# Flamingo gated layer in raw Bass: load counts for the attention operand stacks, scratch for the softmax reciprocals, and expert-weight load semaphores

A Trainium2 kernel in raw Bass, reviewed for correctness before it was run.

## The reference

~~~python
import numpy as np
import jax
import jax.numpy as jnp
def _softmax(x, axis=-1):
    return jax.nn.softmax(x, axis=axis)
def _gelu(x):
    return jax.nn.gelu(x, approximate=True)
def _silu(x):
    return jax.nn.silu(x)
def _sigmoid(x):
    return jax.nn.sigmoid(x)
def _layernorm(x, axis=-1, eps=1e-05):
    m = jnp.mean(x, axis=axis, keepdims=True)
    v = jnp.var(x, axis=axis, keepdims=True)
    return (x - m) / jnp.sqrt(v + eps)
def _scatter_add(tgt, idx, src, axis=0):
    return tgt.at[idx].add(src)
def _segment_sum(src, seg, n):
    return jax.ops.segment_sum(src, seg, n)
kernel_name = 'mk_flamingo_gated_d1_seqx_r4_7cbdac'
def setup_inputs(seed: int=0):
    np.random.seed(seed)
    _w = jnp.asarray
    def _rec_inputs():
        import jax
        import jax.numpy as jnp
        _rk = jax.random.key(seed)
        x = -0.0002928 + 1 * jax.random.normal(jax.random.fold_in(_rk, 1), (4, 512, 256), jnp.float32)
        _lenS = 512 - jax.random.randint(jax.random.fold_in(_rk, 7), (4,), 0, max(1, 512 // 4) + 1, jnp.int32)
        _lenS2 = 512 - jax.random.randint(jax.random.fold_in(_rk, 8), (4,), 0, max(1, 512 // 4) + 1, jnp.int32)
        _ctx_512P = jax.random.normal(jax.random.fold_in(_rk, 11), (4, 16, 128), jnp.float32)
        _ctx_512c = jax.random.dirichlet(jax.random.fold_in(_rk, 511), 0.3 * jnp.ones((16,), jnp.float32), (4, 512))
        _ctx_512t = jnp.einsum('bsk,bkd->bsd', _ctx_512c, _ctx_512P)
        _ctx_512t = _ctx_512t * jax.lax.rsqrt(jnp.mean(jnp.square(_ctx_512t)) + 1e-12) * 0.953939
        ctx_512 = 0.00222621 + 0.99962 * (_ctx_512t + 0.3 * jax.random.normal(jax.random.fold_in(_rk, 611), (4, 512, 128), jnp.float32))
        _g = jax.random.normal(jax.random.fold_in(_rk, 9001), (2, 1), jnp.float32)
        _g = jnp.sign(_g) * jnp.maximum(jnp.abs(_g), 1.0) + (_g == 0) * 1.0
        g_xattn = _g[0]
        g_ffn = _g[1]
        return (x, ctx_512, g_xattn, g_ffn)
    x, ctx_512, g_xattn, g_ffn = _rec_inputs()
    def _L0_xattn_setup():
        import jax, jax.numpy as jnp
        import numpy as np
        B, T, TC, C, CC, H = (2, 512, 128, 256, 128, 16)
        D = C // H
        def _heads(t):
            b, l, _ = t.shape
            return t.reshape(b, l, H, D).transpose(0, 2, 1, 3)
        key = jax.random.key(seed)
        ks = jax.random.split(key, 18)
        w = lambda k, i, o: jax.random.normal(k, (i, o), jnp.float32) / np.sqrt(i).astype(np.float32)
        return {'x': jax.random.normal(ks[0], (B, T, C), jnp.float32), 'cross_input': jax.random.normal(ks[1], (B, TC, CC), jnp.float32), 'Wk': w(ks[2], C, C), 'bk': jnp.zeros((C,), jnp.float32), 'Wq': w(ks[3], C, C), 'bq': jnp.zeros((C,), jnp.float32), 'Wv': w(ks[4], C, C), 'bv': jnp.zeros((C,), jnp.float32), 'Wck': w(ks[5], CC, C), 'bck': jnp.zeros((C,), jnp.float32), 'Wcq': w(ks[6], C, C), 'bcq': jnp.zeros((C,), jnp.float32), 'Wcv': w(ks[7], CC, C), 'bcv': jnp.zeros((C,), jnp.float32), 'Wp': w(ks[8], C, C), 'bp': jnp.zeros((C,), jnp.float32)}
    _L0_xattn_all = _L0_xattn_setup()
    _L0_xattn_in = {k: v for k, v in _L0_xattn_all.items() if k in ('Wk', 'bk', 'Wq', 'bq', 'Wv', 'bv', 'Wck', 'bck', 'Wcq', 'bcq', 'Wcv', 'bcv', 'Wp', 'bp')}
    del _L0_xattn_all
    def _L0_ffn_setup():
        import jax, jax.numpy as jnp
        import numpy as np
        HIDDEN = 256
        NUM_EXPERTS = 8
        TOP_K = 2
        key = jax.random.key(seed)
        k_x, k_r, k_w1, k_w2 = jax.random.split(key, 4)
        x = jax.random.normal(k_x, (4, 512, HIDDEN), dtype=jnp.float32)
        router_w = jax.random.normal(k_r, (NUM_EXPERTS, HIDDEN), dtype=jnp.float32) * HIDDEN ** (-0.5)
        w1 = jax.random.normal(k_w1, (NUM_EXPERTS, HIDDEN, 2 * HIDDEN), dtype=jnp.float32) * HIDDEN ** (-0.5)
        w2 = jax.random.normal(k_w2, (NUM_EXPERTS, 2 * HIDDEN, HIDDEN), dtype=jnp.float32) * (2 * HIDDEN) ** (-0.5)
        return {'x': x, 'router_w': router_w, 'w1': w1, 'w2': w2}
    _L0_ffn_all = _L0_ffn_setup()
    _L0_ffn_in = {k: v for k, v in _L0_ffn_all.items() if k in ('router_w', 'w1', 'w2')}
    del _L0_ffn_all
    return {'x': x, 'ctx_512': ctx_512, 'g_xattn': g_xattn, 'g_ffn': g_ffn, 'L0_xattn_Wk': _L0_xattn_in['Wk'], 'L0_xattn_bk': _L0_xattn_in['bk'], 'L0_xattn_Wq': _L0_xattn_in['Wq'], 'L0_xattn_bq': _L0_xattn_in['bq'], 'L0_xattn_Wv': _L0_xattn_in['Wv'], 'L0_xattn_bv': _L0_xattn_in['bv'], 'L0_xattn_Wck': _L0_xattn_in['Wck'], 'L0_xattn_bck': _L0_xattn_in['bck'], 'L0_xattn_Wcq': _L0_xattn_in['Wcq'], 'L0_xattn_bcq': _L0_xattn_in['bcq'], 'L0_xattn_Wcv': _L0_xattn_in['Wcv'], 'L0_xattn_bcv': _L0_xattn_in['bcv'], 'L0_xattn_Wp': _L0_xattn_in['Wp'], 'L0_xattn_bp': _L0_xattn_in['bp'], 'L0_ffn_router_w': _L0_ffn_in['router_w'], 'L0_ffn_w1': _L0_ffn_in['w1'], 'L0_ffn_w2': _L0_ffn_in['w2']}
def reference(x, ctx_512, g_xattn, g_ffn, L0_xattn_Wk, L0_xattn_bk, L0_xattn_Wq, L0_xattn_bq, L0_xattn_Wv, L0_xattn_bv, L0_xattn_Wck, L0_xattn_bck, L0_xattn_Wcq, L0_xattn_bcq, L0_xattn_Wcv, L0_xattn_bcv, L0_xattn_Wp, L0_xattn_bp, L0_ffn_router_w, L0_ffn_w1, L0_ffn_w2):
    import jax
    import jax.numpy as jnp
    def _L0_xattn_ref(x, cross_input, Wk, bk, Wq, bq, Wv, bv, Wck, bck, Wcq, bcq, Wcv, bcv, Wp, bp):
        import jax, jax.numpy as jnp
        import numpy as np
        B, T, TC, C, CC, H = (2, 512, 128, 256, 128, 16)
        D = C // H
        def _heads(t):
            b, l, _ = t.shape
            return t.reshape(b, l, H, D).transpose(0, 2, 1, 3)
        scale = np.float32(1.0 / np.sqrt(D))
        q = _heads(x @ Wq + bq)
        k = _heads(x @ Wk + bk)
        v = _heads(x @ Wv + bv)
        att = jnp.einsum('bhqd,bhkd->bhqk', q, k) * scale
        causal = jnp.tril(jnp.ones((T, T), bool))
        att = jnp.where(causal[None, None], att, -jnp.inf)
        y = jnp.einsum('bhqk,bhkd->bhqd', jax.nn.softmax(att, axis=-1), v)
        qc = _heads(x @ Wcq + bcq)
        kc = _heads(cross_input @ Wck + bck)
        vc = _heads(cross_input @ Wcv + bcv)
        attc = jnp.einsum('bhqd,bhkd->bhqk', qc, kc) * scale
        y = y + jnp.einsum('bhqk,bhkd->bhqd', jax.nn.softmax(attc, axis=-1), vc)
        y = y.transpose(0, 2, 1, 3).reshape(x.shape[0], T, C)
        return y @ Wp + bp
    def _L0_ffn_ref(x, router_w, w1, w2):
        import jax, jax.numpy as jnp
        import numpy as np
        HIDDEN = 256
        NUM_EXPERTS = 8
        TOP_K = 2
        bsz, seq, hidden = x.shape
        tokens = x.reshape(-1, hidden)
        logits = tokens @ router_w.T
        topk_vals, topk_idx = jax.lax.top_k(logits, TOP_K)
        weights = jax.nn.softmax(topk_vals, axis=-1)
        h = jnp.einsum('td,edf->etf', tokens, w1)
        h = jax.nn.gelu(h, approximate=False)
        out_all = jnp.einsum('etf,efd->etd', h, w2)
        out_ted = jnp.transpose(out_all, (1, 0, 2))
        gathered = jnp.take_along_axis(out_ted, topk_idx[:, :, None], axis=1)
        output = jnp.sum(weights[:, :, None] * gathered, axis=1)
        return output.reshape(bsz, seq, hidden)
    x = x + jnp.tanh(g_xattn[0]) * _L0_xattn_ref(_layernorm(x, axis=-1), ctx_512, L0_xattn_Wk, L0_xattn_bk, L0_xattn_Wq, L0_xattn_bq, L0_xattn_Wv, L0_xattn_bv, L0_xattn_Wck, L0_xattn_bck, L0_xattn_Wcq, L0_xattn_bcq, L0_xattn_Wcv, L0_xattn_bcv, L0_xattn_Wp, L0_xattn_bp)
    x = x + jnp.tanh(g_ffn[0]) * _L0_ffn_ref(_layernorm(x, axis=-1), L0_ffn_router_w, L0_ffn_w1, L0_ffn_w2)
    return x
_drawn_inputs = setup_inputs
def setup_inputs(seed=0):
    import zlib
    import numpy as np
    out = dict(_drawn_inputs(seed))
    spreads = {'L0_xattn_bk': (0.0, 0.1),
     'L0_xattn_bq': (0.0, 0.1),
     'L0_xattn_bv': (0.0, 0.1),
     'L0_xattn_bck': (0.0, 0.1),
     'L0_xattn_bcq': (0.0, 0.1),
     'L0_xattn_bcv': (0.0, 0.1),
     'L0_xattn_bp': (0.0, 0.1)}
    factors = {}
    for name, (base, spread) in spreads.items():
        noise = np.random.default_rng([zlib.crc32(name.encode()), seed]).standard_normal(out[name].shape)
        drawn = base * np.exp(spread * noise) if base else spread * noise
        out[name] = jnp.asarray(drawn.astype(out[name].dtype))
    for name, factor in factors.items():
        out[name] = (out[name] * factor).astype(out[name].dtype)
    return out
~~~

## The kernel before

This version failed with a semaphore race:

~~~text
SemaphoreRace: PE (I-3883) waits for semaphore $122 s_stack0 >= 320, which can be met by SP (I-752) (incremented it to 304), SP (I-753) (incremented it to 320) and also by SP (I-768) (incremented it to 560), SP (I-769) (incremented it to 576): on hardware the wait may pass after either.
~~~

Parts that the change does not touch are left out, as marked.

~~~python
from contextlib import ExitStack
import concourse.bass as bass
from concourse import mybir
F32 = mybir.dt.float32
F16 = mybir.dt.float16
BF16 = mybir.dt.bfloat16
U32 = mybir.dt.uint32
ACT = mybir.ActivationFunctionType
ALU = mybir.AluOpType
X = mybir.AxisListType.X
P = 128
EPS = 1e-5
MASKED = -1e30
def flamingo_layer(nc, x, ctx_512, g_xattn, g_ffn, Wk, bk, Wq, bq, Wv, bv, Wck, bck, Wcq, bcq,
                   Wcv, bcv, Wp, bp, router_w, w1, w2, out):
    B, T, C = x.shape
    S, CC = ctx_512.shape[1:]
    H = 16
    D = C // H
    TT = T // P
    KT = C // P
    G = H // 4
    NE, _, F = w1.shape
    FT = F // P
    SCALE = 0.25
    assert D == 16 and SCALE == float(D) ** -0.5 and T == S == 512 and C == 256 and CC == P and F == 512
    CQ, CK, CCQ, CV, CP, CCK, CCV = 0, 2, 4, 6, 8, 10, 11
    NCH = 12
    PROJ = [(CQ, KT), (CK, KT), (CCQ, KT), (CCK, 1)]
    NPT = len(PROJ) * KT
    NPJ = NPT + TT
    proj_dram = nc.dram_tensor("proj_dram", [B, 4, 2, C, T], F16).ap()
    v_dram = nc.dram_tensor("v_dram", [B, TT, P, 2, H * 32], F32).ap()
    x1_dram = nc.dram_tensor("x1_dram", [B, TT, P, C], F32).ap()
    x2t_dram = nc.dram_tensor("x2t_dram", [B, 2, C, T], F16).ap()
    gate_dram = nc.dram_tensor("gate_dram", [B, P, TT * NE], F32).ap()
# ... lines 37 to 39 left out
    with ExitStack() as whole:
        def sem(name):
            return whole.enter_context(nc.semaphore(name))
        def wait(eng, s, value):
            if not (isinstance(value, int) and value <= 0):
                eng.wait_ge(s, value)
        bank = whole.enter_context(nc.psum_tensor("bank", [P, 8, 512], F32))
        ident = whole.enter_context(nc.sbuf_tensor("ident", [P, P], F32))
        ident_bf = whole.enter_context(nc.sbuf_tensor("ident_bf", [P, P], BF16))
        future = whole.enter_context(nc.sbuf_tensor("future", [P, P], BF16))
        w_hi = whole.enter_context(nc.sbuf_tensor("w_hi", [P, NCH, C], F16))
        w_lo = whole.enter_context(nc.sbuf_tensor("w_lo", [P, NCH, C], F16))
        tanh_g = whole.enter_context(nc.sbuf_tensor("tanh_g", [P, 2], F32))
        tick = whole.enter_context(nc.sbuf_tensor("tick", [P, 1], F32))
        pool_tick = whole.enter_context(nc.sbuf_tensor("pool_tick", [P, 1], F32))
        half_neg = whole.enter_context(nc.sbuf_tensor("half_neg", [P, TT], F32))
# ... lines 56 to 76 left out
        with ExitStack() as phase:
            def sb(name, shape, dt):
                return phase.enter_context(nc.sbuf_tensor(name, shape, dt))
# ... lines 80 to 263 left out
        NM = 26
        PER_STEP = NM + 3
        FINISH = 4
        MT_CROSS = [("cross", j, q) for j in range(4) for q in range(TT)]
        MT_SELF = [("self3", j, 0) for j in range(4)] + [("self02", j, 0) for j in range(4)] + \
                  [("self1", 0, 0), ("self1", 2, 0)]
        MAX_TILES = MT_CROSS + MT_SELF
        assert len(MAX_TILES) == NM
        def step_tiles(g, first, last):
            cuts = [3, 7, 10, 14, 18, 22, 26, 26] if g else [3, 7, 10, 13, 17, 21, 26, 26]
            units, at = [], 0
            for u in range(8):
                tiles = []
                if u == 2 and not (g == 0 and first):
                    tiles.append(("turn_cross", g - 1, 0))
                if g == 0 and not first and u == 3:
                    tiles += [("turn_y", 0, 0), ("turn_y", 1, 0)]
# ... lines 281 to 286 left out
                    tiles.append(("turn_self", g, 0))
                    if not (last and g == G - 1):
                        tiles.append(("turn_max", g + 1, 0))
                units.append(tiles)
            return units
        FIRST_BATCH = NM + 1 + G * PER_STEP - 1
        PER_BATCH = G * PER_STEP + FINISH
        assert FIRST_BATCH % 2 == 0 and PER_BATCH % 2 == 0
        def ring_index(b, n):
            if isinstance(b, int) and b == 0:
                return NM + 1 + n, 4 + (NM + 1 + n) % 2
            return b * PER_BATCH + (FIRST_BATCH - PER_BATCH + n), 4 + n % 2
        def turned(b, g, half, last):
            tile = ("turn_cross", g, 0) if half else ("turn_self", g, 0)
            n = 0
            for k in range(G):
                for tiles in step_tiles(k, isinstance(b, int) and b == 0, last):
                    for one in tiles:
                        n += 1
                        if one == tile:
                            return ring_index(b, n)[0]
            tile = (tile[0], g % G, 0)
            step = [one for tiles in step_tiles(G - 1, False, False) for one in tiles]
            return ring_index(b, step.index(tile) + 1 - len(step))[0]
        s_zeroed = sem("s_zeroed")
        s_stack = [sem(f"s_stack{g}") for g in range(G)]
        s_scores = sem("s_scores")
        s_exp = sem("s_exp")
        s_causal = sem("s_causal")
        s_pv = sem("s_pv")
        s_oout = sem("s_oout")
        s_full = sem("s_full")
        s_free = sem("s_free")
        s_link = sem("s_link")
        s_maxrow = sem("s_maxrow")
        s_xa = sem("s_xa")
        s_x1out = sem("s_x1out")
        s_tbp = sem("s_tbp")
        s_ones = sem("s_ones")
        LOADS = 10
        with ExitStack() as phase:
            def sb(name, shape, dt):
                return phase.enter_context(nc.sbuf_tensor(name, shape, dt))
            q_st = sb("q_st", [P, G, 2, 4, T], F16)
            k_st = sb("k_st", [P, G, 2, 4, T], F16)
            v_st = sb("v_st", [P, G, 2, TT, 4 * 32], F32)
            probs = sb("probs", [P, 4, 4, T], F32)
            o_sb = sb("o_sb", [P, 2, T], F32)
            negmax = sb("negmax", [P, TT, 8], F32)
            maxrow = sb("maxrow", [8, T], F16)
            ones_row = sb("ones_row", [1, T], F16)
            rec = sb("rec", [P, TT, 4], F32)
            part = sb("part", [P, TT, 4, D], F32)
            y = sb("y", [P, TT, C], F32)
            yt_hi = sb("yt_hi", [P, KT, T], F16)
            yt_lo = sb("yt_lo", [P, KT, T], F16)
            xa = sb("xa", [P, TT, C], F32)
            x1 = sb("x1", [P, TT, C], F32)
            tbp = sb("tbp", [P, C], F32)
            block = phase.enter_context(nc.Block())
            @block.sync
            def _(sp):
                def load_group(b, g):
                    rows = slice(g * 64, (g + 1) * 64)
                    for n, (dst, which) in enumerate(((q_st, 0), (q_st, 2))):
                        for half in range(2):
                            for rep in range(2):
                                r = 32 * half + 16 * rep
                                sp.dma_start(dst[r:r + 16, g, n], proj_dram[b, which, half, rows, :].rearrange(
                                    "(j d) n -> d j n", d=D)).then_inc(s_stack[g], 16)
                    for n, (dst, which) in enumerate(((k_st, 1), (k_st, 3))):
                        for rep in range(2):
                            for half in range(2):
                                r = 32 * rep + 16 * half
                                sp.dma_start(dst[r:r + 16, g, n], proj_dram[b, which, half, rows, :].rearrange(
                                    "(j d) n -> d j n", d=D)).then_inc(s_stack[g], 16)
                    for n in range(2):
                        sp.dma_start(v_st[:, g, n], v_dram[b, :, :, n, g * 128:(g + 1) * 128].rearrange(
                            "t p e -> p t e")).then_inc(s_stack[g], 16)
                def max_rows(step, g, ring):
                    sp.wait_ge(s_free, ring + 1)
                    for n in range(2):
                        sp.dma_start(q_st[127:128, g, n], maxrow[4 * n:4 * n + 4, :]).then_inc(s_maxrow, 16)
                sp.wait_ge(s_ones, 1)
                for g in range(G):
                    load_group(0, g)
                sp.dma_start(tbp[:], bp.partition_broadcast(P)).then_inc(s_tbp, 16)
                sp.wait_ge(s_zeroed, 2)
                for g in range(G):
                    for n in range(2):
                        for j in range(4):
# ... lines 378 to 428 left out
            def _(act):
                def out_of_bank(b, g, half, last=False):
                    act.wait_ge(s_pv, b * 32 + g * 8 + 4 * half + 4)
                    if not (isinstance(b, int) and b == 0 and g == 0):
                        act.wait_ge(s_full, turned(b, g - 1, half, last))
                    act.activation(o_sb[:, half, :], bank[:, 6 + half, :], ACT.Copy).then_inc(s_oout, 1)
# ... lines 435 to 441 left out
                                act.activation(probs[:, u % 4, 2 * pair:2 * pair + 2, 0:n],
                                               bank[:, 2 * pair:2 * pair + 2, 0:n], ACT.Exp).then_inc(s_exp, 1)
                            if u == 1 and not (first and g == 0):
                                out_of_bank(b, g - 1, 1, last)
                            if u == 5:
                                out_of_bank(b, g, 0, last)
                batch(0, True, False)
                with act.Fori(1, B - 1) as b:
                    batch(b, False, False)
                batch(B - 1, False, True)
                out_of_bank(B - 1, G - 1, 1, True)
            @block.vector
            def _(dve):
                links = [0]
                dve.memset(k_st[64:128].bitcast(F32), 0.0).then_inc(s_zeroed, 1)
                dve.wait_ge(s_tbp, 16)
                dve.tensor_scalar(tbp[:], tbp[:], tanh_g[:, 0:1], None, ALU.mult).then_inc(s_tbp, 1)
                dve.wait_ge(s_tbp, 17)
                def consume(b, n, tile, step, link):
                    kind, a, q = tile
                    ring, at = ring_index(b, n) if n is not None else step
                    dve.wait_ge(s_full, ring + 1)
                    bk_ = bank[:, at, :]
                    if kind == "cross":
                        ins = dve.tensor_reduce(negmax[:, q, 4 + a:5 + a], bk_, X, ALU.max, negate=True)
                    elif kind == "self3":
                        ins = dve.tensor_reduce(negmax[:, 3, a:a + 1], bk_, X, ALU.max, negate=True)
                    elif kind == "self02":
                        dve.tensor_reduce(negmax[:, 0, a:a + 1], bk_[:, 0:P], X, ALU.max, negate=True)
                        ins = dve.tensor_reduce(negmax[:, 2, a:a + 1], bk_[:, P:T], X, ALU.max, negate=True)
                    elif kind == "self1":
                        ins = dve.tensor_reduce(negmax[:, 1, a:a + 2], bk_.rearrange("p (j n) -> p j n", j=2), X,
                                                ALU.max, negate=True)
                    elif kind == "turn_max":
                        wait(dve, s_maxrow, step_no(b, a) * 32)
                        ins = dve.tensor_copy(maxrow[:], bank[0:8, at, :])
                    elif kind in ("turn_self", "turn_cross"):
                        g = a % G
                        o = bk_.rearrange("p (t j e) -> p t j e", t=TT, j=4)
                        dve.reciprocal(rec[:], o[:, :, :, D]).then_inc(s_link, 1)
                        link = link + 1
                        dve.wait_ge(s_link, link)
                        r = rec[:].unsqueeze(3).broadcast_to([P, TT, 4, D])
                        yg = y[:, :, g * 64:(g + 1) * 64].rearrange("p t (j d) -> p t j d", j=4)
                        if kind == "turn_self":
                            ins = dve.tensor_tensor(yg, o[:, :, :, 0:D], r, ALU.mult)
                        else:
                            dve.tensor_tensor(part[:], o[:, :, :, 0:D], r, ALU.mult).then_inc(s_link, 1)
                            link = link + 1
                            dve.wait_ge(s_link, link)
                            ins = dve.tensor_tensor(yg, yg, part[:], ALU.add)
                    elif kind == "turn_y":
                        dve.tensor_copy(yt_hi[:, a, :], bk_).then_inc(s_link, 1)
                        link = link + 1
                        dve.wait_ge(s_link, link)
                        ins = dve.tensor_tensor(yt_lo[:, a, :], bk_, yt_hi[:, a, :], ALU.subtract)
                    elif kind == "project":
                        if a == 0:
                            dve.wait_ge(s_xa, b_of(b) * 16)
                            wait(dve, s_x1out, b_of(b) * 16 - 16)
                        xs = xa[:, 2 * a:2 * a + 2, :]
                        dve.tensor_tensor(xs, xs, tbp[:].unsqueeze(1).broadcast_to([P, 2, C]), ALU.add).then_inc(s_link, 1)
                        link = link + 1
                        dve.wait_ge(s_link, link)
                        ins = dve.scalar_tensor_tensor(out=x1[:, 2 * a:2 * a + 2, :],
                                                       in0=bk_.rearrange("p (t c) -> p t c", t=2),
                                                       scalar=tanh_g[:, 0:1], in1=xs, op0=ALU.mult, op1=ALU.add)
                    ins.then_inc(s_free, 1)
                    return link
                def b_of(b):
                    return b
                def step_no(b, g):
                    return b * 4 + g
                def batch(b, first, last, link):
                    n = 0
                    for g in range(G):
                        for tiles in step_tiles(g, first, last):
                            for tile in tiles:
                                link = consume(b, n, tile, None, link)
                                n += 1
                    return link, n
                for n, tile in enumerate(MAX_TILES + [("turn_max", 0, 0)]):
                    consume(0, None, tile, (n, 4 + n % 2), 0)
                LINKS = [G + 2 * (G - 1), G * 3 + 4]
# ... lines 526 to 529 left out
                at, n = batch(B - 1, False, True, at)
                for k, tile in enumerate((("turn_cross", G - 1, 0), ("turn_y", 0, 0), ("turn_y", 1, 0),
                                          ("project", 0, 0), ("project", 1, 0))):
                    if tile[0] == "project" and tile[1] == 0:
# ... lines 534 to 537 left out
            def _(pe):
                def scores_for_max(slot, tile, bk_):
                    kind, a, q = tile
                    def own(j, q, to, width):
                        pe.matmul(bk_[:, to:to + width], q_st[0:96, slot, 0, j, q * P:(q + 1) * P],
                                  k_st[0:96, slot, 0, j, 0:width], start=True, stop=False)
                        return pe.matmul(bk_[:, to + width - P:to + width], ident_bf[:], future[:], start=False, stop=True)
                    if kind == "cross":
                        return pe.matmul(bk_, q_st[0:96, slot, 1, a, q * P:(q + 1) * P], k_st[0:96, slot, 1, a, :],
                                         start=True, stop=True)
                    if kind == "self3":
                        return own(a, 3, 0, T)
                    if kind == "self02":
                        own(a, 0, 0, P)
                        return own(a, 2, P, 3 * P)
                    own(a, 1, 0, 2 * P)
                    return own(a + 1, 1, 2 * P, 2 * P)
                def tile_of(b, ring, at, tile):
                    kind, a, q = tile
                    bk_ = bank[:, at, :]
                    wait(pe, s_free, ring - 1)
                    if kind in ("cross", "self3", "self02", "self1"):
                        last = scores_for_max(q_slot[0], tile, bk_)
                    elif kind == "turn_max":
                        pe.wait_ge(s_free, ring)
                        for t in range(TT):
                            last = pe.transpose(bank[0:8, at, t * P:(t + 1) * P], negmax[:, t, :], ident[:])
                    elif kind in ("turn_self", "turn_cross"):
                        half = int(kind == "turn_cross")
                        pe.wait_ge(s_oout, b * 8 + 2 * a + half + 1)
                        for t in range(TT):
                            last = pe.transpose(bk_[:, t * P:(t + 1) * P], o_sb[:, half, t * P:(t + 1) * P], ident[:])
                    elif kind == "turn_y":
                        pe.wait_ge(s_free, ring - a)
                        for t in range(TT):
                            last = pe.transpose(bk_[:, t * P:(t + 1) * P], y[:, t, a * P:(a + 1) * P], ident[:])
                    elif kind == "project":
                        pe.wait_ge(s_free, ring - a)
                        for t in range(2):
# ... lines 577 to 598 left out
                def batch(b, first, last_batch):
                    n = 0
                    for g in range(G):
                        pe.wait_ge(s_maxrow, b * 128 + 32 * (g + 1))
                        units = step_tiles(g, first, last_batch)
                        for u in range(8):
# ... lines 605 to 612 left out
                            if u == 0 and not (last_batch and g == G - 1):
                                nb = b + 1 if g < G - 1 else b + 2
                                pe.wait_ge(s_stack[(g + 1) % G], nb * (16 * LOADS))
                            if u > 0 or not (first and g == 0):
                                values(b, g - 1 if u == 0 else g, (u - 1) % 8)
                            q_slot[0] = (g + 1) % G
                            for tile in units[u]:
                                ring, at = ring_index(b, n)
                                tile_of(b, ring, at, tile)
                                n += 1
                    return n
                pe.wait_ge(s_zeroed, 2)
                pe.wait_ge(s_ones, 1 + 16 * 32)
                pe.wait_ge(s_stack[0], 16 * LOADS)
                for n, tile in enumerate(MAX_TILES + [("turn_max", 0, 0)]):
                    tile_of(0, n, 4 + n % 2, tile)
                batch(0, True, False)
                with pe.Fori(1, B - 1) as b:
                    batch(b, False, False)
                n = batch(B - 1, False, True)
                values(B - 1, G - 1, 7)
                for k, tile in enumerate((("turn_cross", G - 1, 0), ("turn_y", 0, 0), ("turn_y", 1, 0),
                                          ("project", 0, 0), ("project", 1, 0))):
                    ring, at = ring_index(B - 1, n + k)
                    tile_of(B - 1, ring, at, tile)
        s_lw = sem("s_lw")
        s_x1in = sem("s_x1in")
        s_wr = sem("s_wr")
        s_stats2 = sem("s_stats2")
        s_aggr2 = sem("s_aggr2")
        s_var2 = sem("s_var2")
        s_rstd2 = sem("s_rstd2")
        s_xn2 = sem("s_xn2")
        s_tr2 = sem("s_tr2")
        s_tr2hi = sem("s_tr2hi")
        s_tr2lo = sem("s_tr2lo")
        s_logit = sem("s_logit")
        s_logitc = sem("s_logitc")
        s_x2out = sem("s_x2out")
        s_lgout = sem("s_lgout")
        s_lg = sem("s_lg")
        s_route = sem("s_route")
        s_gap = sem("s_gap")
        s_gexp = sem("s_gexp")
        s_x2in = sem("s_x2in")
        s_accin = sem("s_accin")
        s_we = sem("s_we")
        s_ehi = sem("s_ehi")
        s_elo = sem("s_elo")
        s_h = sem("s_h")
        s_gelu = sem("s_gelu")
        s_hhi = sem("s_hhi")
        s_hlo = sem("s_hlo")
        s_y = sem("s_y")
        s_acc = sem("s_acc")
        s_out = sem("s_out")
        with ExitStack() as phase:
            def sb(name, shape, dt):
                return phase.enter_context(nc.sbuf_tensor(name, shape, dt))
            x_in = sb("x1_in", [P, TT, C], F32)
            stats = sb("stats2", [P, TT, 6], F32)
            mean_var = sb("mean_var2", [P, TT, 2], F32)
            var_eps = sb("var_eps2", [P, TT], F32)
            rstd = sb("rstd2", [P, TT], F32)
            xn = sb("xn2", [P, TT, C], F32)
            xt_st = sb("xt_st", [P, 2, KT, T], F16)
            wr = sb("wr", [P, KT, NE], F32)
            wr_hi = sb("wr_hi", [P, KT, NE], F16)
            wr_lo = sb("wr_lo", [P, KT, NE], F16)
            lg_st = sb("lg_st", [P, TT, NE], F32)
            lg = sb("lg", [P, B, TT, NE], F32)
            top = sb("top", [P, B, TT, 8], F32)
            top_i = sb("top_i", [P, B, TT, 8], U32)
            top_f = sb("top_f", [P, B, TT, 8], F32)
            gap = sb("gap", [P, B, TT], F32)
            gap_e = sb("gap_e", [P, B, TT], F32)
            g_first = sb("g_first", [P, B, TT], F32)
            g_second = sb("g_second", [P, B, TT], F32)
            g_sum = sb("g_sum", [P, B, TT], F32)
            number = sb("number", [P, NE], F32)
            gate = sb("gate", [P, B, TT, NE], F32)
            gate2 = sb("gate2", [P, B, TT, NE], F32)
            x2t = sb("x2t", [P, B, 2, KT, T], F16)
            acc = sb("acc", [P, B, TT, C], F32)
            we = sb("we", [P, 2, KT * F + FT * C], F32)
            we_hi = sb("we_hi", [P, 2, KT * F + FT * C], F16)
            we_lo = sb("we_lo", [P, 2, KT * F + FT * C], F16)
            h32 = sb("h32", [P, 2, FT, T], F32)
            h_hi = sb("h_hi", [P, 2, FT, T], F16)
            h_lo = sb("h_lo", [P, 2, FT, T], F16)
            block = phase.enter_context(nc.Block())
            @block.sync
            def _(sp):
                for k in range(KT):
                    sp.dma_start(wr[:, k, :], router_w[:, k * P:(k + 1) * P].rearrange("e p -> p e"),
                                 allow_slow_non_contiguous=True).then_inc(s_wr, 16)
                with sp.Fori(0, B) as b:
                    sp.wait_ge(s_xn2, b)
                    sp.dma_start(x_in[:], x1_dram[b].rearrange("t p c -> p t c")).then_inc(s_x1in, 16)
                    sp.wait_ge(s_tr2lo, b * KT + KT)
                    for half in range(2):
                        sp.dma_start(x2t_dram[b, half].rearrange("(k p) n -> p k n", p=P),
                                     xt_st[:, half]).then_inc(s_x2out, 16)
                    sp.wait_ge(s_logitc, b + 1)
                    sp.dma_start(gate_dram[b], lg_st[:].rearrange("p t e -> p (t e)")).then_inc(s_lgout, 16)
                sp.wait_ge(s_lgout, 16 * B)
                sp.dma_start(lg[:].rearrange("p b t e -> p b (t e)"), gate_dram.rearrange("b p n -> p b n")).then_inc(s_lg, 16)
                sp.wait_ge(s_x2out, 32 * B)
                for b in range(B):
                    for half in range(2):
                        sp.dma_start(x2t[:, b, half], x2t_dram[b, half].rearrange("(k p) n -> p k n",
                                                                                  p=P)).then_inc(s_x2in, 16)
                    sp.dma_start(acc[:, b], x1_dram[b].rearrange("t p c -> p t c")).then_inc(s_accin, 16)
                with sp.Fori(0, NE // 2) as half_e:
                    e = half_e * 2
                    for par in range(2):
                        if par == 0:
                            sp.wait_ge(s_elo, e)
                        else:
                            sp.wait_ge(s_elo, e)
                        sp.dma_start(we[:, par, 0:KT * F].rearrange("p (k f) -> p k f", k=KT),
                                     w1[e + par].rearrange("(k p) f -> p k f", p=P)).then_inc(s_we, 16)
                        sp.dma_start(we[:, par, KT * F:].rearrange("p (k c) -> p k c", k=FT),
                                     w2[e + par].rearrange("(k p) c -> p k c", p=P)).then_inc(s_we, 16)
                sp.wait_ge(s_acc, NE * B * TT)
                for b in range(B):
                    sp.dma_start(out_rows[b].rearrange("t p c -> p t c"), acc[:, b]).then_inc(s_out, 16)
                sp.wait_ge(s_out, 16 * B)
            @block.gpsimd
            def _(pool):
                with pool.Fori(0, B) as b:
                    pool.wait_ge(s_var2, b + 1)
                    pool.tensor_tensor(rstd[:], var_eps[:], half_neg[:], ALU.pow).then_inc(s_rstd2, 1)
            @block.scalar
            def _(act):
                with act.Fori(0, B) as b:
                    for k in range(KT):
                        act.wait_ge(s_tr2, b * KT + k + 1)
                        if k == 0:
                            act.wait_ge(s_x2out, b * 32)
                            act.wait_ge(s_logit, b)
                        act.activation(xt_st[:, 0, k, :], bank[:, k, :], ACT.Copy).then_inc(s_tr2hi, 1)
                act.wait_ge(s_gap, 1)
                act.activation(gap_e[:], gap[:], ACT.Exp).then_inc(s_gexp, 1)
                def gelu(e, first):
                    for par in range(2):
                        for b in range(B):
                            for m in range(FT):
                                i = (par * B + b) * FT + m
                                act.wait_ge(s_h, e * (B * FT) + (i + 1))
                                wait(act, s_hlo, e * (B * FT) + (i - 2 * FT + 1))
                                act.activation(h32[:, b % 2, m, :], bank[:, m, :], ACT.Gelu).then_inc(s_gelu, 1)
                gelu(0, True)
                with act.Fori(1, NE // 2) as half_e:
                    e = half_e * 2
                    gelu(e, False)
            @block.vector
            def _(dve):
                for e in range(NE):
                    last = dve.memset(number[:, e:e + 1], float(e))
                last.then_inc(s_route, 1)
                dve.wait_ge(s_wr, 16 * KT)
                dve.tensor_copy(wr_hi[:], wr[:]).then_inc(s_route, 1)
# ... lines 776 to 794 left out
                    for k in range(KT):
                        dve.wait_ge(s_tr2hi, b * KT + k + 1)
                        dve.tensor_tensor(xt_st[:, 1, k, :], bank[:, k, :], xt_st[:, 0, k, :], ALU.subtract).then_inc(s_tr2lo, 1)
                    dve.wait_ge(s_logit, b + 1)
                    dve.wait_ge(s_lgout, b * 16)
                    dve.tensor_copy(lg_st[:].rearrange("p t e -> p (t e)"), bank[:, 2, 0:TT * NE]).then_inc(s_logitc, 1)
                dve.wait_ge(s_lg, 16)
                for b in range(B):
                    for t in range(TT):
                        last = dve.max(top[:, b, t, :], lg[:, b, t, :])
                last.then_inc(s_route, 1)
                dve.wait_ge(s_route, 3)
                for b in range(B):
                    for t in range(TT):
                        dve.max_index(top_i[:, b, t, :], top[:, b, t, :], lg[:, b, t, :])
                dve.tensor_tensor(gap[:], top[:, :, :, 1], top[:, :, :, 0], ALU.subtract).then_inc(s_gap, 1)
                dve.wait_ge(s_gap, 1)
                dve.tensor_copy(top_f[:], top_i[:]).then_inc(s_route, 1)
                dve.wait_ge(s_gexp, 1)
                dve.tensor_scalar(g_sum[:], gap_e[:], 1.0, None, ALU.add).then_inc(s_route, 1)
                dve.wait_ge(s_route, 5)
                dve.reciprocal(g_first[:], g_sum[:]).then_inc(s_route, 1)
                dve.wait_ge(s_route, 6)
                dve.tensor_scalar(g_first[:], g_first[:], tanh_g[:, 1:2], None, ALU.mult).then_inc(s_route, 1)
                dve.wait_ge(s_route, 7)
                dve.tensor_tensor(g_second[:], g_first[:], gap_e[:], ALU.mult).then_inc(s_route, 1)
                dve.wait_ge(s_route, 8)
                for b in range(B):
                    for t in range(TT):
                        dve.tensor_scalar(gate[:, b, t, :], number[:], top_f[:, b, t, 0:1], g_first[:, b, t:t + 1],
                                          ALU.is_equal, ALU.mult)
                        last = dve.tensor_scalar(gate2[:, b, t, :], number[:], top_f[:, b, t, 1:2],
                                                 g_second[:, b, t:t + 1], ALU.is_equal, ALU.mult)
                last.then_inc(s_route, 1)
                dve.wait_ge(s_route, 9)
                dve.tensor_tensor(gate[:], gate[:], gate2[:], ALU.add).then_inc(s_route, 1)
                dve.wait_ge(s_route, 10)
                dve.wait_ge(s_accin, 16 * B)
                def split_expert(e, par):
                    dve.wait_ge(s_we, e * 32 + (par + 1) * 32)
                    wait(dve, s_y, e * (B * TT) + (par - 1) * (B * TT))
                    dve.tensor_copy(we_hi[:, par, :], we[:, par, :]).then_inc(s_ehi, 1)
                    dve.wait_ge(s_ehi, e + (par + 1))
                    dve.tensor_tensor(we_lo[:, par, :], we[:, par, :], we_hi[:, par, :], ALU.subtract).then_inc(s_elo, 1)
                def accumulate(e, i, t):
                    b = i % B
                    par = i // B % 2
                    dve.wait_ge(s_y, e * (B * TT) + (i * TT + t + 1))
                    yb = bank[:, 4 + t, 0:C]
                    ex = e + (i // B)
                    dve.scalar_tensor_tensor(out=acc[:, b, t, :], in0=yb, scalar=gate[:, b, t, bass.ds(ex, 1)],
                                             in1=acc[:, b, t, :], op0=ALU.mult, op1=ALU.add).then_inc(s_acc, 1)
                def pair(e, first):
                    for i in range(2 * B):
                        if i % B == 0:
                            pass
                        for m in range(FT):
                            n = e * (B * FT) + (i * FT + m)
                            dve.wait_ge(s_gelu, n + 1)
                            wait(dve, s_y, e * (B * TT) + (i - 1) * TT)
                            dve.tensor_copy(h_hi[:, i % 2, m, :], h32[:, i % 2, m, :]).then_inc(s_hhi, 1)
                            if not (first and i == 0):
                                accumulate(e, i - 1, m)
                            dve.wait_ge(s_hhi, n + 1)
                            dve.tensor_tensor(h_lo[:, i % 2, m, :], h32[:, i % 2, m, :], h_hi[:, i % 2, m, :],
                                              ALU.subtract).then_inc(s_hlo, 1)
                        if i == 0:
                            split_expert(e, 1)
                        if i == B:
                            if first is not None:
                                split_expert(e + 2, 0)
                split_expert(0, 0)
                pair(0, True)
                with dve.Fori(1, NE // 2 - 1) as half_e:
                    e = half_e * 2
                    pair(e, False)
                pair(NE - 2, None)
                for t in range(TT):
                    accumulate(NE - 2, 2 * B - 1, t)
            @block.tensor
            def _(pe):
# ... lines 876 to 893 left out
                def up(e, i):
                    par, b = i // B, i % B
                    if b == 0:
                        pe.wait_ge(s_elo, e + (par + 1))
                    for m in range(FT):
                        wait(pe, s_gelu, e * (B * FT) + (i * FT + m - FT + 1))
                        for k in range(KT):
                            cols = slice(k * F + m * P, k * F + (m + 1) * P)
                            for w, a in ((we_hi, 0), (we_hi, 1), (we_lo, 0)):
                                last = pe.matmul(bank[:, m, :], w[:, par, cols], x2t[:, b, a, k, :],
                                                 start=(k == 0 and w is we_hi and a == 0),
                                                 stop=(k == KT - 1 and w is we_lo))
                        last.then_inc(s_h, 1)
                def down(e, i):
                    par = i // B % 2
                    for t in range(TT):
                        if t == 0:
                            pe.wait_ge(s_hlo, e * (B * FT) + (i + 1) * FT)
                        wait(pe, s_acc, e * (B * TT) + (i * TT + t - TT + 1))
                        for k in range(FT):
                            cols = slice(KT * F + k * C, KT * F + (k + 1) * C)
                            for h, w in ((h_hi, we_hi), (h_hi, we_lo), (h_lo, we_hi)):
                                last = pe.matmul(bank[:, 4 + t, 0:C], h[:, i % 2, k, t * P:(t + 1) * P], w[:, par, cols],
                                                 start=(k == 0 and h is h_hi and w is we_hi),
                                                 stop=(k == FT - 1 and h is h_lo))
# ... lines 919 to 929 left out
_INS = ['x', 'ctx_512', 'g_xattn', 'g_ffn', 'L0_xattn_Wk', 'L0_xattn_bk', 'L0_xattn_Wq', 'L0_xattn_bq',
        'L0_xattn_Wv', 'L0_xattn_bv', 'L0_xattn_Wck', 'L0_xattn_bck', 'L0_xattn_Wcq', 'L0_xattn_bcq',
        'L0_xattn_Wcv', 'L0_xattn_bcv', 'L0_xattn_Wp', 'L0_xattn_bp', 'L0_ffn_router_w', 'L0_ffn_w1', 'L0_ffn_w2']
_OUTS = [((4, 512, 256), 'float32')]
def kernel(**inputs):
# ... lines 935 to 940 left out
    for name in _INS:
        a = _np.ascontiguousarray(inputs[name])
        arrays[f"in_{name}_dram"] = a
        args.append(nc.dram_tensor(f"in_{name}_dram", a.shape, _mybir.dt.from_np(a.dtype), kind="ExternalInput").ap())
    for i, (shape, dtype) in enumerate(_OUTS):
        dt = _mybir.dt.from_np(_np.dtype(dtype))
        args.append(nc.dram_tensor(f"out_{i}_dram", shape, dt, kind="ExternalOutput").ap())
# ... lines 948 to 952 left out
~~~

## The change

The attention phase makes TensorE wait for every DMA that fills a head group's q, k and v stacks, so `LOADS` is set to the number of transfers `load_group` issues. The self and cross turns each get their own half of `rec`, so adjacent turns do not share the reciprocal scratch. In the expert phase each half of the `we` buffer gets its own load semaphore, so a split waits only for the transfers that fill its half.

~~~diff
--- before.py
+++ after.py
@@ -322,9 +322,9 @@
         s_xa = sem("s_xa")
         s_x1out = sem("s_x1out")
         s_tbp = sem("s_tbp")
         s_ones = sem("s_ones")
-        LOADS = 10
+        LOADS = 18
         with ExitStack() as phase:
             def sb(name, shape, dt):
                 return phase.enter_context(nc.sbuf_tensor(name, shape, dt))
             q_st = sb("q_st", [P, G, 2, 4, T], F16)
@@ -334,9 +334,9 @@
             o_sb = sb("o_sb", [P, 2, T], F32)
             negmax = sb("negmax", [P, TT, 8], F32)
             maxrow = sb("maxrow", [8, T], F16)
             ones_row = sb("ones_row", [1, T], F16)
-            rec = sb("rec", [P, TT, 4], F32)
+            rec = sb("rec", [P, 2, TT, 4], F32)
             part = sb("part", [P, TT, 4, D], F32)
             y = sb("y", [P, TT, C], F32)
             yt_hi = sb("yt_hi", [P, KT, T], F16)
             yt_lo = sb("yt_lo", [P, KT, T], F16)
@@ -477,12 +477,13 @@
                         ins = dve.tensor_copy(maxrow[:], bank[0:8, at, :])
                     elif kind in ("turn_self", "turn_cross"):
                         g = a % G
                         o = bk_.rearrange("p (t j e) -> p t j e", t=TT, j=4)
-                        dve.reciprocal(rec[:], o[:, :, :, D]).then_inc(s_link, 1)
+                        half = int(kind == "turn_cross")
+                        dve.reciprocal(rec[:, half], o[:, :, :, D]).then_inc(s_link, 1)
                         link = link + 1
                         dve.wait_ge(s_link, link)
-                        r = rec[:].unsqueeze(3).broadcast_to([P, TT, 4, D])
+                        r = rec[:, half].unsqueeze(3).broadcast_to([P, TT, 4, D])
                         yg = y[:, :, g * 64:(g + 1) * 64].rearrange("p t (j d) -> p t j d", j=4)
                         if kind == "turn_self":
                             ins = dve.tensor_tensor(yg, o[:, :, :, 0:D], r, ALU.mult)
                         else:
@@ -655,9 +656,9 @@
         s_gap = sem("s_gap")
         s_gexp = sem("s_gexp")
         s_x2in = sem("s_x2in")
         s_accin = sem("s_accin")
-        s_we = sem("s_we")
+        s_we = [sem(f"s_we{n}") for n in range(2)]
         s_ehi = sem("s_ehi")
         s_elo = sem("s_elo")
         s_h = sem("s_h")
         s_gelu = sem("s_gelu")
@@ -730,11 +731,11 @@
                             sp.wait_ge(s_elo, e)
                         else:
                             sp.wait_ge(s_elo, e)
                         sp.dma_start(we[:, par, 0:KT * F].rearrange("p (k f) -> p k f", k=KT),
-                                     w1[e + par].rearrange("(k p) f -> p k f", p=P)).then_inc(s_we, 16)
+                                     w1[e + par].rearrange("(k p) f -> p k f", p=P)).then_inc(s_we[par], 16)
                         sp.dma_start(we[:, par, KT * F:].rearrange("p (k c) -> p k c", k=FT),
-                                     w2[e + par].rearrange("(k p) c -> p k c", p=P)).then_inc(s_we, 16)
+                                     w2[e + par].rearrange("(k p) c -> p k c", p=P)).then_inc(s_we[par], 16)
                 sp.wait_ge(s_acc, NE * B * TT)
                 for b in range(B):
                     sp.dma_start(out_rows[b].rearrange("t p c -> p t c"), acc[:, b]).then_inc(s_out, 16)
                 sp.wait_ge(s_out, 16 * B)
@@ -830,9 +831,9 @@
                 dve.tensor_tensor(gate[:], gate[:], gate2[:], ALU.add).then_inc(s_route, 1)
                 dve.wait_ge(s_route, 10)
                 dve.wait_ge(s_accin, 16 * B)
                 def split_expert(e, par):
-                    dve.wait_ge(s_we, e * 32 + (par + 1) * 32)
+                    dve.wait_ge(s_we[par], e * 16 + 32)
                     wait(dve, s_y, e * (B * TT) + (par - 1) * (B * TT))
                     dve.tensor_copy(we_hi[:, par, :], we[:, par, :]).then_inc(s_ehi, 1)
                     dve.wait_ge(s_ehi, e + (par + 1))
                     dve.tensor_tensor(we_lo[:, par, :], we[:, par, :], we_hi[:, par, :], ALU.subtract).then_inc(s_elo, 1)
~~~

## The check

The check is the build for the chip, then a run in the instruction-level simulator with its race detector on. The run must end, and the outputs must be finite and agree with the reference within bounds. The ways it can end:

A. it passes
B. a data race: two accesses to the same memory (SBUF, PSUM or DRAM) that nothing orders, a PSUM bank conflict among them
C. a semaphore race: a wait that different increments can meet, or an increment or clear that is not ordered with a wait and can change what the wait sees
D. deadlock or hang: instructions wait on each other for ever, whether the build finds the cycle, the simulator stops, or the run times out
E. NaN or inf turns up in an output or on the way
F. wrong values: finite, but they differ from the reference by more than the check allows
G. a read of memory that was never written or still holds another tile's data, or an access out of bounds
H. the build refuses the kernel: no space, an operand or instruction that the hardware rules do not allow, or a check of the builder such as low-precision accumulation
I. the chip stops the program with an error

## The review, before the run

**`s_stack`, the reported fault.** `load_group` issues 2·2·2 q loads, 2·2·2 k loads and 2 v loads. That is 18 DMAs, or 288 per batch. The message agrees: I-752 takes the count to 304 = 288+16, and I-769 takes it to 576 = 2·288. With `LOADS = 18`, `nb * (16 * LOADS)` is 288, 576, 864 and 1152, so each wait needs every increment of its batch and no subset can meet it.
- A group's next load must follow TensorE's last use of that group. That use comes after the wait, so no later increment should be able to help meet it. SP's ordering wait is in lines not shown.
- Deadlock: group 0 of batch b is last read by `values(b, 0, 7)` at step 1, unit 0. The wait for its next load stands at step 3, unit 0. Group 3 is released at step 0 of the next batch and awaited at step 2. All 18 DMAs are issued without a wait between them, so the larger count adds no cycle.

**`rec`.** Outside the last batch's last step, turns lie several ring tiles apart, and the `s_free`/`s_full` exchange orders them. At the tail, `turn_self` of group 3 is followed directly by `turn_cross`. TensorE waits only for `ring - 1`, so the old shared `rec` was rewritten with no wait after its reader.
- `rec[:, half]` now separates the two, and each half is reused only about a step later.
- `rec[:, half]` is [P, TT, 4], the shape of `o[:, :, :, D]`, and the broadcast keeps its rank.
- `y` at the same tail: the add waits on `s_link` from two VectorE ops issued after the self product, so the product has finished.
- `s_link` counts are unchanged: 10 for the first batch and 16 afterwards, matching `LINKS`.

**`s_we[par]`.** Each SP trip adds 32 to each semaphore. The wait `e * 16 + 32` gives 32, 64, 96 and 128 for e = 0, 2, 4 and 6.
- SP waits `s_elo >= e`, so both earlier splits have finished reading `we` before either half is reloaded. No later trip's increment can meet an earlier wait.
- Split order is (0,0), (0,1), (2,0), (2,1) and so on. `s_elo` is e+par+1 after each, as `up` expects.
- `split_expert(e + 2, 0)` runs at i = B. The `s_elo >= e + 2` its load needs was reached at i = 0, so there is no cycle.
- `we_hi` reuse is held by `s_y`: e·16 for par 1, and e·16+16 for the next par 0. Both cover the last reader.

**Other semaphores fed by DMA.**
- `s_maxrow`: 32 per step. TensorE waits for the full count, and the next pair follows a later `turn_max`.
- `s_x2out`: ScalarE waits b·32, before trip b's stores can be issued.
- `s_lgout` and `s_x1in`: one DMA in flight at a time.
- `s_accin` and `s_wr`: waited at their totals.

**Expert pipeline.** `h32` is held by `s_hlo` two iterations back. `h_hi` is held by `s_y >= e·16+(i-1)·4`. Banks 0–3 are held by `s_gelu`, and banks 4–7 by `s_acc`. The counts close over the `Fori` trips at 32 per pair of experts.

**PSUM in attention.** Ring banks 4 and 5 alternate with `s_free >= ring - 1`. `FIRST_BATCH` = 142 and `PER_BATCH` = 120 are even, so bank parity survives batch boundaries. A second `start=True` in a ring bank comes only after the first group has stopped. The PSUM page of the Trainium skill says such a start clears bits, not data.

**Space and numerics.** Attention needs about 140 KB per partition plus about 14 KB of constants, and `rec` adds 64 bytes. One more semaphore is harmless. The arithmetic is unchanged: fp16 hi/lo pairs, with a rounded max that cancels in the softmax.

**Least trust.** The hidden SP batch loop (reuse waits, `xa`, the `x1` stores) and TensorE's `s_x2in` wait deserve it. The earlier failure may have stopped the run before later batches and the expert phase were checked.

A 0.62, B 0.12, C 0.11, D 0.04, E 0.01, F 0.05, G 0.02, H 0.02, I 0.01

Forecast: A

## The result

The version passed the check.

## Why

**The stack loads decide it.** The failing run reports a wait on `s_stack0 >= 320`. The second load of the group's second batch meets it (304, then 320), and so do later increments of the same batch (560, 576). 576 is 2·288, so a batch brings 288, or 18 transfers. `load_group` issues 8 loads into `q_st`, 8 into `k_st` and 2 into `v_st`, which is 18.

With `LOADS = 18`, `pe.wait_ge(s_stack[(g + 1) % G], nb * (16 * LOADS))` asks for 288, 576, 864 and 1152, always the running total at the end of a batch. No part of that batch's transfers can meet it. With 10, the second-batch wait could pass after two of the 18 loads, with most of the stack still arriving. The DMA page of the Trainium skill says an intermediate semaphore value does not tell which bytes have landed.

**Reciprocal scratch.** In the last batch, `turn_self` of group 3 is followed directly by `turn_cross`. TensorE waits there for `wait(pe, s_free, ring - 1)`, which can leave the tile just before unconsumed. With one `rec`, no wait in the lines shown ordered the write of the cross `reciprocal` after the read of the self multiply. `rec[:, half]` gives the two turns separate bytes.

Everywhere else, a `turn_max` follows `turn_self`. Its `pe.wait_ge(s_free, ring)` covers every earlier tile, so that stretch was already ordered. Had only the `reciprocal` been changed to `half`, the reader's view `r` would have kept one dimension too many for its `broadcast_to` (not run). The version changes both.

**Expert weights.** Each SP trip adds 32 to each `s_we[par]`, and `dve.wait_ge(s_we[par], e * 16 + 32)` asks for 32, 64, 96 and 128 for e = 0, 2, 4 and 6. `sp.wait_ge(s_elo, e)` holds each trip until both splits of the trip before are done, so no later increment can meet an earlier wait.

With the single `s_we`, the first wait for 32 stood against four transfers of the same trip, and any two could meet it. A slip to `e * 32 + 32` would stop the run. At e = 2 the split would wait for 96 while only 64 had been issued, and the next trip needs `s_elo >= 4`, which that split must help to reach (not run).

**Reuse of the split weights.** `wait(dve, s_y, e * (B * TT) + (par - 1) * (B * TT))` gives e·16 for half 1 and e·16+16 for the next half 0. Each is the count after the last `down` that read that half.

**Not settled.** The failing run names only `s_stack0`. No run shows the shared `rec` or the single `s_we` being reported, so both faults are read from the lines. Why the old waits for 160 on the first batch were not named first is also open. What holds SP before it reloads a group lies in lines left out above. The passing run shows only that the whole was accepted.

## On a chip

The pass leaves open how ScalarE's tables for `ACT.Exp` and `ACT.Gelu` round on a chip: the activation tables page of the Trainium skill gives `exp` an error bound of 400 ulp and `gelu` one of 4. Nothing shown says whether the simulator evaluates those tables, how wide the check's margin is, or whether a close router choice could flip.

## The review in hindsight

The forecast of A was right. The step that decided it was counting the transfers, "That is 18 DMAs, or 288 per batch", and checking that number against the tool's message (304 = 288+16, 576 = 2·288) instead of trusting the new constant. The review then listed every value the changed wait takes and found each one equal to a full total.

It did the same for `s_we[par]`. It matched 32, 64, 96 and 128 against 32 per trip, and named `s_elo >= e` as the line that keeps a later trip's increments away. It also followed the `s_y` holds on `we_hi` and the tail order of `turn_self` and `turn_cross`.

One soft statement, "no later increment should be able to help meet it", rests on an SP wait in lines left out above. The review said so and named that loop among the least trusted places. No real flaw shows.

## What to carry to other kernels

Where a wait covers several DMAs on one semaphore, count the transfers in the loop that issues them and make the wait equal the full running total for every trip. A smaller number can be met by the wrong subset. When two buffer halves are loaded in the same trip and waited for separately, give each half its own semaphore, and find the line that stops the next trip's increments from arriving before the wait. After an earlier run that stopped on one race, trace the later phases by hand, since that run may say nothing about them.
